# Window attention, quantised convolution with batch norm, residual convolutions and MLP

A Trainium2 kernel in Tile, and a series of changes to it. Each change is traced through the code, then its result is given.

Three stages run in turn over 128 partitions, which hold eight strips of sixteen channels, and they pass the images `x1` and `y1` through DRAM. `attention_block` walks 32 row blocks of eight window groups; TensorE forms projections, scores, transposes and value products in PSUM, VectorE and ScalarE do the softmax, and a pipeline over units staggers `scores`, `turn`, `attend`, `fold` and `project`. The position rows of the next block are filled into `xw` between units, and `mlp` closes each block and stores it. `quant_conv` quantises `x1` and the weights, convolves and gathers batch-norm statistics, and `conv_tail` runs three more convolutions and a final MLP with rows of each layer staggered by one step. Semaphores are generated from the recorded reads and writes of each tile, and the slot counts of each tag bound how far the stages may run ahead.

## The inputs

The reference program's inputs, by name, type and shape:

~~~text
x: float32 [4, 16, 512, 512]
L0_conv_pos_w: float32 [16, 1, 3, 3]
L0_conv_pos_b: float32 [16]
L0_conv_alpha1: float32 [1, 1, 16]
L0_conv_beta1: float32 [1, 1, 16]
L0_conv_color1: float32 [16, 16]
L0_conv_qkv_w: float32 [48, 16]
L0_conv_qkv_b: float32 [48]
L0_conv_proj_w: float32 [16, 16]
L0_conv_proj_b: float32 [16]
L0_conv_alpha2: float32 [1, 1, 16]
L0_conv_beta2: float32 [1, 1, 16]
L0_conv_color2: float32 [16, 16]
L0_conv_fc1_w: float32 [64, 16]
L0_conv_fc1_b: float32 [64]
L0_conv_fc2_w: float32 [16, 64]
L0_conv_fc2_b: float32 [16]
L1_conv_weight: float32 [16, 16, 3, 3]
L1_conv_gamma: float32 [16]
L1_conv_beta: float32 [16]
L2_conv_w1: float32 [16, 16, 3, 3]
L2_conv_b1: float32 [16]
L2_conv_w2: float32 [16, 16, 3, 3]
L2_conv_b2: float32 [16]
L3_conv_conv_w: float32 [16, 16, 3, 3]
L3_conv_w1: float32 [128, 16]
L3_conv_b1: float32 [128]
L3_conv_w2: float32 [16, 128]
L3_conv_b2: float32 [16]
~~~

## The kernel

This version passes the check below.

~~~python
from contextlib import ExitStack
import numpy as np
import concourse.bacc as bacc
import concourse.bass as bass
import concourse.tile as tile
from concourse import bass_isa, mybir
from concourse._compat import with_exitstack
from concourse.bass_utils import run_bass_kernel_spmd
F32 = mybir.dt.float32
BF16 = mybir.dt.bfloat16
AF = mybir.ActivationFunctionType
ALU = mybir.AluOpType
AX = mybir.AxisListType
PSUM = bass.MemoryType.PSUM
DRAM = bass.MemoryType.DRAM
B, C, H, W = 4, 16, 512, 512
P = 128
HR = H // 2
WP = W + 2
NS = 8
NH, HD = 2, 8
WS = 8
T = WS * WS
HID0, HID3 = 64, 128
QP = 127.0
ROUND = 12582912.0
BN_EPS = 1e-5
ACT_MAX = 6.0
_MATS = [
    ("color1", P), ("color2", P), ("wq", P), ("wk", P), ("wv", P), ("proj", P),
    ("fc1", P), ("fc2", 32), ("w1", 2 * HID3), ("w2", 2 * 32),
    ("ident", P), ("fold", T), ("same", P),
]
_VECS = [
    ("pos_w", 9), ("pos_b", 1), ("alpha1", 1), ("beta1", 1), ("alpha2", 1),
    ("beta2", 1), ("q_b", 1), ("k_b", 1), ("v_b", 1), ("proj_b", 1), ("fc1_b", 1),
    ("fc2_b", 1), ("gamma", 1), ("beta", 1), ("l2_b1", 1), ("l2_b2", 1),
    ("l3_b1", 1), ("l3_b2", 1), ("head", 2), ("par", 2),
]
def _offsets(items):
    at, out = 0, {}
    for name, n in items:
        out[name] = slice(at, at + n)
        at += n
    return out, at
MAT_AT, N_MAT = _offsets(_MATS)
VEC_AT, N_VEC = _offsets(_VECS)
def _halves(r0, n):
    for half in range(2):
        a = max(0, half * HR + r0)
        z = min(H, half * HR + r0 + n)
        if z > a:
            yield half, a, z - a, a - half * HR - r0
def _load_rows(nc, dst, src, r0, n):
    for half, a, m, at in _halves(r0, n):
        part = dst[64 * half : 64 * half + 64]
        if at:
            nc.vector.memset(part[:, 0:at, :], 0.0)
        if at + m < n:
            nc.vector.memset(part[:, at + m : n, :], 0.0)
        nc.sync.dma_start(part[:, at : at + m, :], src[:, a : a + m, :])
def _store_rows(nc, dst, src, r0, n):
    for half in range(2):
        a = half * HR + r0
        nc.sync.dma_start(dst[:, a : a + n, :], src[64 * half : 64 * half + 64])
def _zero_outside(nc, t, rows):
    r0, n = rows
    if r0 < 0:
        nc.vector.memset(t[0:64, 0 : min(n, -r0), :], 0.0)
    if r0 + n > HR:
        nc.vector.memset(t[64:128, max(0, HR - r0) : n, :], 0.0)
def _pad_columns(nc, t):
    nc.gpsimd.memset(t[:, :, 0 : WP : WP - 1], 0.0)
@with_exitstack
def conv_chain(ctx: ExitStack, tc: tile.TileContext, x, mats, vecs, convs, out):
    nc = tc.nc
    const = ctx.enter_context(tc.tile_pool(name="const", bufs=1))
    dram = ctx.enter_context(tc.tile_pool(name="dram", bufs=1, space=DRAM))
    x1 = dram.tile([B * C, H, W], F32, name="x1")
    y1 = dram.tile([B * C, H, W], F32, name="y1")
    mat = const.tile([P, N_MAT], F32, name="mat")
    vec = const.tile([P, N_VEC], F32, name="vec")
    conv = const.tile([P, 4, 9, P], F32, name="conv")
    nc.sync.dma_start(mat, mats)
    nc.sync.dma_start(vec, vecs)
    nc.scalar.dma_start(conv, convs)
    def m(name):
        return mat[:, MAT_AT[name]]
    def v(name):
        return vec[:, VEC_AT[name]]
    peak = const.tile([P, HR // WS], F32, name="peak")
    attention_block(tc, x, x1, m, v, peak)
    scale, shift = quant_conv(tc, x1, y1, const, conv[:, 0], m, v, peak)
    conv_tail(tc, y1, out, conv, scale, shift, m, v)
@with_exitstack
def attention_block(ctx: ExitStack, tc, x, x1, m, v, peak):
    nc = tc.nc
    NB = HR // WS
    NJ = W // WS
    CJ = 8
    NC = NJ // CJ
    N = CJ * T
    V1 = C + 1
    wts = ctx.enter_context(tc.tile_pool(name="l0w", bufs=1))
    px = ctx.enter_context(tc.tile_pool(name="l0x", bufs=2))
    pa = ctx.enter_context(tc.tile_pool(name="l0a", bufs=2))
    psS = ctx.enter_context(tc.tile_pool(name="l0s", bufs=2, space=PSUM))
    psT = ctx.enter_context(tc.tile_pool(name="l0t", bufs=2, space=PSUM))
    psG = ctx.enter_context(tc.tile_pool(name="l0g", bufs=2, space=PSUM))
    def folded(name, alpha, color):
        scaled = wts.tile([P, P], F32, name=f"s_{name}")
        nc.vector.tensor_scalar(scaled, m(name), v(alpha), None, ALU.mult)
        ps = psG.tile([P, 512], F32, tag="g", name=f"pw_{name}")
        nc.tensor.matmul(ps[:, 0:P], m(color), scaled, start=True, stop=True)
        return ps[:, 0:P]
    def folded_bias(weights, rhs, bias, name):
        ps = psG.tile([P, 512], F32, tag="g", name=f"pb_{name}")
        nc.tensor.matmul(ps[:, 0:1], weights, rhs, start=True, stop=True)
        b = wts.tile([P, 1], F32, name=f"b_{name}")
        nc.vector.tensor_tensor(b, ps[:, 0:1], bias, ALU.add)
        return b
    def kept(ap, name):
        t = wts.tile([P, P], F32, name=f"w_{name}")
        nc.vector.tensor_copy(t, ap)
        return t
    wq = kept(folded("wq", "alpha1", "color1"), "q")
    wk = kept(folded("wk", "alpha1", "color1"), "k")
    fc1 = kept(folded("fc1", "alpha2", "color2"), "fc1")
    wv = wts.tile([P, 2, 4, C], F32, name="w_v")
    nc.vector.tensor_copy(
        wv, folded("wv", "alpha1", "color1").rearrange("p (g w c) -> p w g c", g=4, w=2)
    )
    qb = folded_bias(m("wq"), v("beta1"), v("q_b"), "q")
    kb = folded_bias(m("wk"), v("beta1"), v("k_b"), "k")
    vb = folded_bias(m("wv"), v("beta1"), v("v_b"), "v")
    pb = folded_bias(m("proj"), vb, v("proj_b"), "p")
    f1b = folded_bias(m("fc1")[0:32], v("beta2")[0:32], v("fc1_b"), "f1")
    qs = wts.tile([P, 2], F32, name="qs")
    nc.vector.tensor_scalar(qs, v("head"), HD**-0.5, None, ALU.mult)
    qhb = wts.tile([P, 2], F32, name="qhb")
    nc.vector.tensor_scalar(qhb, qs, qb, None, ALU.mult)
    kpb = wts.tile([P, 2], F32, name="kpb")
    nc.vector.tensor_scalar(kpb, v("par"), kb, None, ALU.mult)
    vals, outs = [], []
    for i in range(2):
        t = wts.tile([P, CJ, 4, 2 * V1], F32, name=f"vals{i}")
        nc.gpsimd.memset(t, 0.0)
        for w in range(2):
            nc.gpsimd.memset(t[64 * w : 64 * w + 64, :, :, V1 * w + C], 1.0)
        vals.append(t)
        t = wts.tile([P, CJ, NS, NH, HD], F32, name=f"outs{i}")
        nc.gpsimd.memset(t, 0.0)
        outs.append(t)
    def load(i):
        t = px.tile([P, WS + 2, WP], F32, tag="xin", name=f"xin{i}")
        _pad_columns(nc, t)
        _load_rows(nc, t[:, :, 1 : W + 1], x, i * WS - 1, WS + 2)
        return t
    def position_row(xin, xw, y):
        o = xw[:, :, y, :]
        for tap in range(9):
            dy, dx = divmod(tap, 3)
            src = xin[:, y + dy, dx : dx + W].rearrange("p (j x) -> p j x", x=WS)
            wt = v("pos_w")[:, tap : tap + 1]
            if tap == 0:
                nc.vector.tensor_scalar(o, src, wt, v("pos_b"), ALU.mult, ALU.add)
            else:
                nc.vector.scalar_tensor_tensor(o, src, wt, o, ALU.mult, ALU.add)
        src = xin[:, y + 1, 1 : 1 + W].rearrange("p (j x) -> p j x", x=WS)
        nc.vector.tensor_tensor(o, o, src, ALU.add)
    def projections(xw, i, k):
        n = f"{i}_{k}"
        xc = xw.rearrange("p j y x -> p (j y x)")[:, k * N : (k + 1) * N]
        q = pa.tile([P, CJ, NH, T], F32, tag="q", name=f"q{n}")
        kk = pa.tile([P, CJ, 2, T], F32, tag="k", name=f"k{n}")
        ps = psG.tile([P, 512], F32, tag="g", name=f"pq{n}")
        nc.tensor.matmul(ps, wq, xc, start=True, stop=True)
        for h in range(2):
            nc.scalar.activation(
                q[:, :, h, :], ps.rearrange("p (j t) -> p j t", t=T), AF.Identity,
                bias=qhb[:, h : h + 1], scale=qs[:, h : h + 1],
            )
        ps = psG.tile([P, 512], F32, tag="g", name=f"pk{n}")
        nc.tensor.matmul(ps, wk, xc, start=True, stop=True)
        for w in range(2):
            nc.vector.tensor_scalar(
                kk[:, :, w, :], ps.rearrange("p (j t) -> p j t", t=T),
                v("par")[:, w : w + 1], kpb[:, w : w + 1], ALU.mult, ALU.add,
            )
        ps = psG.tile([P, 512], F32, tag="g", name=f"pv{n}")
        for j in range(CJ):
            for w in range(2):
                nc.tensor.matmul(
                    ps[64 * w : 64 * w + 64, j * 64 : j * 64 + 64],
                    xc[:, j * T : (j + 1) * T],
                    wv[:, w].rearrange("p g c -> p (g c)"),
                    start=True, stop=True,
                )
        val = vals[k % 2]
        for w in range(2):
            half = slice(64 * w, 64 * w + 64)
            nc.scalar.copy(
                val[half].rearrange("p j g c -> p (j g) c")[:, :, V1 * w : V1 * w + C],
                ps[half].rearrange("p (a c) -> p a c", c=C),
            )
        return q, kk, val
    def scores(qkv, n, u):
        q, kk, _ = qkv
        gp, jh = u // 2, u % 2
        ps = psS.tile([P, 2, 4, 2 * T], F32, tag="s", name=f"ps{n}_{u}")
        for jj in range(4):
            for gg in range(2):
                g, j = 2 * gp + gg, 4 * jh + jj
                nc.tensor.matmul(
                    ps[:, gg, jj, :],
                    q[32 * g : 32 * g + 32, j].rearrange("p h t -> p (h t)"),
                    kk[32 * g : 32 * g + 32, j].rearrange("p w t -> p (w t)"),
                    start=True, stop=True,
                )
        flat = ps.rearrange("p g j (w t) -> p (g j w) t", t=T)
        top = pa.tile([P, 16], F32, tag="top", name=f"top{n}_{u}")
        nc.vector.tensor_reduce(top, flat, AX.X, ALU.max)
        e = pa.tile([P, 2, 4, 2 * T], F32, tag="e", name=f"e{n}_{u}", bufs=4)
        ef = e.rearrange("p g j (w t) -> p (g j w) t", t=T)
        nc.vector.tensor_tensor(
            ef, flat, top.unsqueeze(2).to_broadcast([P, 16, T]), ALU.subtract
        )
        ea = e.rearrange("p g j t -> p (g j t)")
        nc.scalar.activation(ea, ea, AF.Exp)
        return e
    def turn(e, n, u):
        ets = []
        for gg in range(2):
            pt = psT.tile([P, 4, P], F32, tag="t", name=f"pt{n}_{u}_{gg}")
            for jj in range(4):
                nc.tensor.transpose(pt[:, jj, :], e[:, gg, jj, :], m("ident"))
            et = pa.tile([P, 4, P], F32, tag="et", name=f"et{n}_{u}_{gg}", bufs=4)
            nc.scalar.copy(et, pt)
            ets.append(et)
        return ets
    def attend(val, ets, o, n, u):
        gp, jh = u // 2, u % 2
        po = psG.tile([P, 512], F32, tag="g", name=f"po{n}_{u}")
        for gg in range(2):
            for jj in range(4):
                at = (jj * 2 + gg) * 2 * V1
                nc.tensor.matmul(
                    po[:, at : at + 2 * V1], ets[gg][:, jj, :],
                    val[:, 4 * jh + jj, 2 * gp + gg, :],
                    start=True, stop=True,
                )
        po = po[:, 0 : 16 * V1].rearrange("p (j s c) -> p j s c", j=4, c=V1)
        rec = pa.tile([P, 4, 4], F32, tag="rec", name=f"rec{n}_{u}")
        nc.vector.reciprocal(rec, po[:, :, :, C])
        for h in range(2):
            half = slice(64 * h, 64 * h + 64)
            nc.vector.tensor_tensor(
                o[half, 4 * jh : 4 * jh + 4, 4 * gp : 4 * gp + 4, h, :],
                po[half, :, :, h * HD : (h + 1) * HD],
                rec[half].unsqueeze(3).to_broadcast([64, 4, 4, HD]),
                ALU.mult,
            )
    def fold(o, n):
        po = psG.tile([P, 512], F32, tag="g", name=f"pc{n}")
        for j in range(CJ):
            nc.tensor.matmul(
                po[:, j * T : (j + 1) * T],
                o[:, j].rearrange("p s h d -> p (s h d)"), m("fold"),
                start=True, stop=True,
            )
        oc = pa.tile([P, N], F32, tag="oc", name=f"oc{n}")
        nc.scalar.copy(oc, po)
        return oc
    def project(xw, oc, n, k):
        pp = psG.tile([P, 512], F32, tag="g", name=f"pp{n}")
        nc.tensor.matmul(pp, m("proj"), oc, start=True, stop=True)
        xc = xw.rearrange("p j y x -> p (j y x)")[:, k * N : (k + 1) * N]
        nc.vector.scalar_tensor_tensor(xc, pp, pb, xc, ALU.add, ALU.add)
    def mlp_hidden(xw, n, k, g):
        xc = xw.rearrange("p j y x -> p (j y x)")[:, k * N : (k + 1) * N]
        ph = psT.tile([P, 4, P], F32, tag="t", name=f"ph{n}_{g}")
        ph = ph.rearrange("p a b -> p (a b)")
        nc.tensor.matmul(
            ph, fc1[32 * g : 32 * g + 32], xc[32 * g : 32 * g + 32], start=True, stop=True
        )
        hid = pa.tile([P, N], F32, tag="hid", name=f"hid{n}_{g}", bufs=3)
        nc.scalar.activation(hid, ph, AF.Gelu, bias=f1b)
        return hid
    def mlp_out(xw, xo, pf, n, k):
        xc = xw[:, k * CJ : (k + 1) * CJ]
        f = pa.tile([P, N], F32, tag="oc", name=f"f{n}")
        nc.scalar.activation(f, pf, AF.Identity, bias=v("fc2_b"))
        nc.gpsimd.tensor_tensor(
            xo[:, :, k * CJ * WS : (k + 1) * CJ * WS].rearrange(
                "p y (j x) -> p j y x", x=WS
            ),
            f.rearrange("p (j y x) -> p j y x", y=WS, x=WS), xc, ALU.add,
        )
    def mlp(xw, i):
        xo = px.tile([P, WS, W], F32, tag="xo", name=f"xo{i}", bufs=1)
        hids, todo = [], [(k, g) for k in range(NC) for g in range(4)]
        for t in range(len(todo) + 1):
            if t < len(todo):
                k, g = todo[t]
                hids.append(mlp_hidden(xw, f"{i}_{k}", k, g))
            if t:
                k, g = todo[t - 1]
                if g == 0:
                    pf = psG.tile([P, 512], F32, tag="g", name=f"pf{i}_{k}")
                nc.tensor.matmul(
                    pf[32 * g : 32 * g + 32], m("fc2"), hids.pop(0), start=True, stop=True
                )
                if g == 3:
                    mlp_out(xw, xo, pf, f"{i}_{k}", k)
        nc.vector.tensor_reduce(
            peak[:, i : i + 1], xo, AX.XY, ALU.max, apply_absolute_value=True
        )
        _store_rows(nc, x1, xo, i * WS, WS)
    def unit(at):
        i, rest = divmod(at, NC * 4)
        k, u = divmod(rest, 4)
        return i, k, u, f"{i}_{k}"
    NU = NB * NC * 4
    POSITION_AT = [(k, 2) for k in range(1, 7)] + [(6, 3), (7, 0)]
    xin, xws, qkvs, es, ets, ocs = {0: load(0)}, {}, {}, {}, {}, {}
    def position(i, y):
        if i < NB:
            if y == 0:
                xws[i] = px.tile([P, NJ, WS, WS], F32, tag="xw", name=f"xw{i}")
            position_row(xin[i], xws[i], y)
    for y in range(WS):
        position(0, y)
    qkvs[0, 0] = projections(xws[0], 0, 0)
    for at in range(NU + 6):
        if at < NU:
            i, k, u, n = unit(at)
            if (k, u) == (0, 0) and i + 1 < NB:
                xin[i + 1] = load(i + 1)
            es[at] = scores(qkvs[i, k], n, u)
            if u == 2 and at + 2 < NU:
                ii, kk, _, _ = unit(at + 2)
                qkvs[ii, kk] = projections(xws[ii], ii, kk)
        if 0 <= at - 2 < NU:
            _, _, u, n = unit(at - 2)
            ets[at - 2] = turn(es.pop(at - 2), n, u)
        if 0 <= at - 3 < NU:
            i, k, u, n = unit(at - 3)
            attend(qkvs[i, k][2], ets.pop(at - 3), outs[k % 2], n, u)
        if 0 <= at - 4 < NU and (at - 4) % 4 == 3:
            i, k, _, n = unit(at - 4)
            ocs[i, k] = fold(outs[k % 2], n)
        if 0 <= at - 5 < NU and (at - 5) % 4 == 3:
            i, k, _, n = unit(at - 5)
            project(xws[i], ocs.pop((i, k)), n, k)
            del qkvs[i, k]
            if k == NC - 1:
                mlp(xws.pop(i), i)
        if at < NU:
            i, k, u, _ = unit(at)
            for y, when in enumerate(POSITION_AT):
                if when == (k, u):
                    position(i + 1, y)
@with_exitstack
def quant_conv(ctx: ExitStack, tc, x1, y1, const, wconv, m, v, peak):
    nc = tc.nc
    R = 8
    one = ctx.enter_context(tc.tile_pool(name="l1c", bufs=1))
    rows = ctx.enter_context(tc.tile_pool(name="l1r", bufs=2))
    ps = ctx.enter_context(tc.tile_pool(name="l1p", bufs=4, space=PSUM))
    def step_of(columns, name):
        most = one.tile([P, 1], F32, name=f"most_{name}")
        nc.vector.tensor_reduce(most, columns, AX.X, ALU.max, apply_absolute_value=True)
        every = one.tile([P, 1], F32, name=f"every_{name}")
        nc.gpsimd.partition_all_reduce(every, most, P, bass_isa.ReduceOp.max)
        step = one.tile([P, 1], F32, name=f"step_{name}")
        nc.vector.tensor_scalar(step, every, 1.0 / QP, None, ALU.mult)
        inv = one.tile([P, 1], F32, name=f"inv_{name}")
        nc.vector.reciprocal(inv, step)
        return step, inv
    def quantise(out, t, inv):
        nc.vector.tensor_scalar(t, t, inv, ROUND, ALU.mult, ALU.add)
        nc.vector.tensor_scalar(t, t, ROUND + QP, ROUND - QP, ALU.min, ALU.max)
        nc.vector.tensor_scalar(out, t, ROUND, None, ALU.subtract)
    sx, ix = step_of(peak, "x")
    wf = one.tile([P, 9 * P], F32, name="wf")
    nc.vector.tensor_copy(wf, wconv.rearrange("p t o -> p (t o)"))
    sw, iw = step_of(wf, "w")
    wq = one.tile([P, 9, P], BF16, name="wq")
    quantise(wq.rearrange("p t o -> p (t o)"), wf, iw)
    stats = one.tile([P, HR, 6], F32, name="stats")
    def load(u):
        at = R - 2 if u == 0 else 0
        t = rows.tile([P, R, W], F32, tag="x", name=f"lx{u}")
        _load_rows(nc, t[:, at:R, :], x1, R * u - R + 1 + at, R - at)
        q = rows.tile([P, R, WP], BF16, tag="q", name=f"lq{u}", bufs=3)
        _pad_columns(nc, q)
        f = t[:, at:R, :]
        quantise(q[:, at:R, 1 : W + 1], f, ix)
        return q
    tiles = {0: load(0)}
    for t in range(HR // R):
        tiles[t + 1] = load(t + 1)
        y = rows.tile([P, R, W], F32, tag="y", name=f"ly{t}")
        for r in range(0, R, 2):
            p = ps.tile([P, 2, W], F32, tag="p", name=f"lp{t}_{r}")
            for tap in range(9):
                dy, dx = divmod(tap, 3)
                for rr in range(2):
                    u, at = divmod(r + rr + dy - 1 + R - 1, R)
                    nc.tensor.matmul(
                        p[:, rr], wq[:, tap], tiles[t + u][:, at, dx : dx + W],
                        start=tap == 0, stop=tap == 8,
                    )
            nc.scalar.copy(y[:, r : r + 2, :], p)
            for rr in range(2):
                nc.vector.bn_stats(stats[:, t * R + r + rr, :], y[:, r + rr, :])
        _store_rows(nc, y1, y, t * R, R)
        del tiles[t]
    def over_strips(col, name):
        p = ps.tile([P, 2, W], F32, tag="p", name=f"pm_{name}")
        nc.tensor.matmul(p[:, 0, 0:1], m("same"), col, start=True, stop=True)
        t = one.tile([P, 1], F32, name=f"os_{name}")
        nc.vector.tensor_scalar(t, p[:, 0, 0:1], 1.0 / NS, None, ALU.mult)
        return t
    def mul(a, b, name):
        t = one.tile([P, 1], F32, name=f"mul_{name}")
        nc.vector.tensor_tensor(t, a, b, ALU.mult)
        return t
    own = one.tile([P, 2], F32, name="own")
    nc.vector.bn_aggr(own, stats.rearrange("p r s -> p (r s)"))
    mean = over_strips(own[:, 0:1], "mean")
    off = one.tile([P, 1], F32, name="off")
    nc.vector.tensor_tensor(off, own[:, 0:1], mean, ALU.subtract)
    spread = one.tile([P, 1], F32, name="spread")
    nc.vector.scalar_tensor_tensor(spread, off, off, own[:, 1:2], ALU.mult, ALU.add)
    var = over_strips(spread, "var")
    s = mul(sx, sw, "s")
    var = mul(mul(var, s, "v1"), s, "v2")
    nc.vector.tensor_scalar(var, var, BN_EPS, None, ALU.add)
    nc.scalar.activation(var, var, AF.Sqrt)
    inv = one.tile([P, 1], F32, name="inv")
    nc.vector.reciprocal(inv, var)
    inv = mul(inv, v("gamma"), "inv")
    scale = const.tile([P, 1], F32, name="scale")
    nc.vector.tensor_tensor(scale, inv, s, ALU.mult)
    shift = const.tile([P, 1], F32, name="shift")
    ms = mul(mean, scale, "ms")
    nc.vector.tensor_tensor(shift, v("beta"), ms, ALU.subtract)
    return scale, shift
@with_exitstack
def conv_tail(ctx: ExitStack, tc, y1, out, conv, scale, shift, m, v):
    nc = tc.nc
    R, RZ = 2, 8
    Z0 = -3
    NT = (HR - 2 * Z0) // R
    NZ = -(-(HR + 6) // RZ)
    ld = ctx.enter_context(tc.tile_pool(name="l3l", bufs=2))
    act = ctx.enter_context(tc.tile_pool(name="l3a", bufs=2))
    psC = ctx.enter_context(tc.tile_pool(name="l3c", bufs=2, space=PSUM))
    psH = ctx.enter_context(tc.tile_pool(name="l3h", bufs=2, space=PSUM))
    psO = ctx.enter_context(tc.tile_pool(name="l3o", bufs=2, space=PSUM))
    zt, ht, xt, yt = {}, {}, {}, {}
    def load_z(u):
        r0 = Z0 + RZ * u
        n = min(RZ, HR + 3 - r0)
        y = ld.tile([P, RZ, W], F32, tag="y", name=f"zy{u}")
        _load_rows(nc, y[:, 0:n, :], y1, r0, n)
        z = act.tile([P, RZ, WP], F32, tag="z", name=f"z{u}", bufs=3)
        _pad_columns(nc, z)
        zi = z[:, 0:n, 1 : W + 1]
        nc.scalar.activation(zi, y[:, 0:n, :], AF.Relu, bias=shift, scale=scale)
        nc.vector.tensor_scalar(zi, zi, ACT_MAX, None, ALU.min)
        _zero_outside(nc, z, (r0, n))
        zt[u] = z
    def z_row(r):
        u, at = divmod(r - Z0, RZ)
        return zt[u][:, at, :]
    def row_of(tiles, first):
        def row(r):
            t, at = divmod(r - first, R)
            return tiles[t][:, at, :]
        return row
    h_row = row_of(ht, Z0 - 1)
    x_row = row_of(xt, Z0 - 2)
    def convolve(layer, row, rows, name):
        p = psC.tile([P, R, W], F32, tag="c", name=name)
        for tap in range(9):
            dy, dx = divmod(tap, 3)
            for r in rows:
                nc.tensor.matmul(
                    p[:, r - rows[0]], conv[:, layer, tap],
                    row(r + dy - 1)[:, dx : dx + W],
                    start=tap == 0, stop=tap == 8,
                )
        return p[:, 0 : len(rows)]
    def step_rows(first, t, low, high):
        return [r for r in range(first + R * t, first + R * t + R) if low <= r <= high]
    def part(t, first, step, rows):
        at = rows[0] - (first + R * step)
        return t[:, at : at + len(rows), :]
    def conv1(t):
        rows = step_rows(Z0 - 1, t, -2, HR + 1)
        if not rows:
            return
        h = act.tile([P, R, WP], F32, tag="h", name=f"h{t}", bufs=4)
        _pad_columns(nc, h)
        ht[t] = h
        p = convolve(1, z_row, rows, f"c1_{t}")
        ho = part(h, Z0 - 1, t, rows)
        nc.scalar.activation(ho[:, :, 1 : W + 1], p, AF.Relu, bias=v("l2_b1"))
        _zero_outside(nc, ho, (rows[0], len(rows)))
    def conv2(t):
        rows = step_rows(Z0 - 2, t, -1, HR)
        if not rows:
            return
        xo = act.tile([P, R, WP], F32, tag="x", name=f"x{t}", bufs=5)
        _pad_columns(nc, xo)
        xt[t] = xo
        p = convolve(2, h_row, rows, f"c2_{t}")
        u, at = divmod(rows[0] - Z0, RZ)
        z = zt[u][:, at : at + len(rows), 1 : W + 1]
        xi = part(xo, Z0 - 2, t, rows)
        nc.vector.scalar_tensor_tensor(
            xi[:, :, 1 : W + 1], p, v("l2_b2"), z, ALU.add, ALU.add
        )
        _zero_outside(nc, xi, (rows[0], len(rows)))
    def conv3(t):
        rows = step_rows(Z0 - 3, t, 0, HR - 1)
        if not rows:
            return
        y = act.tile([P, R, W], F32, tag="y", name=f"y{t}", bufs=3)
        yt[t] = y
        p = convolve(3, x_row, rows, f"c3_{t}")
        nc.vector.tensor_copy(part(y, Z0 - 3, t, rows), p)
    def mlp(t):
        rows = step_rows(Z0 - 3, t, 0, HR - 1)
        if not rows:
            return
        o = act.tile([P, R, W], F32, tag="o", name=f"o{t}", bufs=3)
        jobs = [(r, g, w) for r in range(len(rows)) for w in range(2) for g in range(4)]
        hid = []
        w1 = m("w1").rearrange("p (w n) -> p w n", w=2)
        w2 = m("w2").rearrange("p (w n) -> p w n", w=2)
        for a in range(len(jobs) + 1):
            if a < len(jobs):
                r, g, w = jobs[a]
                quad = slice(32 * g, 32 * g + 32)
                ph = psH.tile([P, W], F32, tag="h", name=f"ph{t}_{a}")
                nc.tensor.matmul(
                    ph, w1[quad, w], yt[t][quad, r, :], start=True, stop=True
                )
                hd = act.tile([P, W], F32, tag="hid", name=f"hid{t}_{a}", bufs=4)
                nc.scalar.activation(hd, ph, AF.Relu, bias=v("l3_b1"))
                hid.append(hd)
            if a:
                r, g, w = jobs[a - 1]
                if (g, w) == (0, 0):
                    po = psO.tile([P, W], F32, tag="o", name=f"po{t}_{r}")
                nc.tensor.matmul(
                    po[32 * g : 32 * g + 32], w2[:, w], hid.pop(0),
                    start=w == 0, stop=w == 1,
                )
                if (g, w) == (3, 1):
                    nc.vector.scalar_tensor_tensor(
                        o[:, r, :], po, v("l3_b2"), x_row(rows[r])[:, 1 : W + 1],
                        ALU.add, ALU.add,
                    )
        _store_rows(nc, out, o[:, 0 : len(rows)], rows[0], len(rows))
    load_z(0)
    for t in range(NT + 3):
        if t % 4 == 0 and t // 4 + 1 < NZ:
            load_z(t // 4 + 1)
        if t < NT:
            conv1(t)
        if 0 <= t - 1 < NT:
            conv2(t - 1)
        if 0 <= t - 2 < NT:
            conv3(t - 2)
        if 0 <= t - 3:
            mlp(t - 3)
def _strips(a):
    return np.tile(np.asarray(a).reshape(C), NS)[:, None]
def _diagonal(a, n):
    k, mm = a.shape
    out = np.zeros((n, k, n, mm), a.dtype)
    for s in range(n):
        out[s, :, s, :] = a
    return out.reshape(n * k, n * mm)
def _pack(a):
    qkv_w = a["L0_conv_qkv_w"].reshape(3, C, C)
    qkv_b = a["L0_conv_qkv_b"].reshape(3, C)
    fc1 = _diagonal(a["L0_conv_fc1_w"].T, 2)
    pair1 = _diagonal(a["L3_conv_w1"].T, 2)
    w2 = a["L3_conv_w2"].T
    pair2 = np.zeros((HID3, 2, 2, C), np.float32)
    for w in range(2):
        pair2[:, w, w, :] = w2
    channel = np.arange(P) % C
    parts = {
        "color1": _diagonal(a["L0_conv_color1"], NS),
        "color2": _diagonal(a["L0_conv_color2"], NS),
        "wq": _diagonal(qkv_w[0].T, NS),
        "wk": _diagonal(qkv_w[1].T, NS),
        "wv": _diagonal(qkv_w[2].T, NS),
        "proj": _diagonal(a["L0_conv_proj_w"].T, NS),
        "fc1": np.tile(fc1, (4, 1)),
        "fc2": _diagonal(a["L0_conv_fc2_w"].T, 2),
        "w1": np.tile(pair1, (4, 1)),
        "w2": pair2.reshape(HID3, 64),
        "ident": np.eye(P, dtype=np.float32),
        "fold": np.tile(np.eye(T, dtype=np.float32), (2, 1)),
        "same": (channel[:, None] == channel[None, :]).astype(np.float32),
        "pos_w": np.tile(a["L0_conv_pos_w"].reshape(C, 9), (NS, 1)),
        "pos_b": _strips(a["L0_conv_pos_b"]),
        "alpha1": _strips(a["L0_conv_alpha1"]),
        "beta1": _strips(a["L0_conv_beta1"]),
        "alpha2": _strips(a["L0_conv_alpha2"]),
        "beta2": _strips(a["L0_conv_beta2"]),
        "q_b": _strips(qkv_b[0]),
        "k_b": _strips(qkv_b[1]),
        "v_b": _strips(qkv_b[2]),
        "proj_b": _strips(a["L0_conv_proj_b"]),
        "fc1_b": np.tile(a["L0_conv_fc1_b"], 2)[:, None],
        "fc2_b": _strips(a["L0_conv_fc2_b"]),
        "gamma": _strips(a["L1_conv_gamma"]),
        "beta": _strips(a["L1_conv_beta"]),
        "l2_b1": _strips(a["L2_conv_b1"]),
        "l2_b2": _strips(a["L2_conv_b2"]),
        "l3_b1": a["L3_conv_b1"][:, None],
        "l3_b2": _strips(a["L3_conv_b2"]),
        "head": (channel[:, None] // HD == np.arange(2)).astype(np.float32),
        "par": (np.arange(P)[:, None] // C % 2 == np.arange(2)).astype(np.float32),
    }
    mats = np.concatenate([parts[name] for name, _ in _MATS], axis=1)
    vecs = np.concatenate([parts[name] for name, _ in _VECS], axis=1)
    convs = np.zeros((NS, C, 4, 9, NS, C), np.float32)
    names = ("L1_conv_weight", "L2_conv_w1", "L2_conv_w2", "L3_conv_conv_w")
    for i, name in enumerate(names):
        taps = a[name].transpose(1, 2, 3, 0).reshape(C, 9, C)
        for s in range(NS):
            convs[s, :, i, :, s, :] = taps
    return {
        "x": a["x"].reshape(B * C, H, W),
        "mats": mats,
        "vecs": vecs,
        "convs": convs.reshape(P, 4, 9, P),
    }
def kernel(**inputs):
    arrays = _pack({name: np.asarray(a) for name, a in inputs.items()})
    nc = bacc.Bacc("TRN2", target_bir_lowering=False, num_devices=1)
    args, fed = [], {}
    for name, a in arrays.items():
        fed[f"in_{name}_dram"] = np.ascontiguousarray(a)
        dt = mybir.dt.from_np(a.dtype)
        args.append(
            nc.dram_tensor(f"in_{name}_dram", a.shape, dt, kind="ExternalInput").ap()
        )
    out = nc.dram_tensor("out_dram", (B * C, H, W), F32, kind="ExternalOutput").ap()
    with tile.TileContext(nc) as tc:
        conv_chain(tc, *args, out)
    r = run_bass_kernel_spmd(nc, [fed], core_ids=[0])
    return r.results[0]["out_dram"].reshape(B, C, H, W)
~~~

## The check

Each version is built for the chip and then run in the instruction-level simulator with its race detector on. The run must end, and the outputs must be finite and agree with the reference within bounds. A version can fail by a data race (a PSUM bank conflict among them), a semaphore race, a deadlock, NaN or inf, wrong values, a read of memory that it has not written, or a refusal by the build. The simulator fills memory that was never written with NaN and refuses most reads of bytes that still belong to an earlier tile. Tile gives a tile its slot at its first write; tiles of one tag take their slots in the order in which the code first writes them, while other ready work may be reordered; a deadlock over slots is found when the kernel is built.

## Change 1, to the kernel above

~~~diff
--- before.py
+++ after.py
@@ -321,7 +321,6 @@
         k, u = divmod(rest, 4)
         return i, k, u, f"{i}_{k}"
     NU = NB * NC * 4
-    POSITION_AT = [(k, 2) for k in range(1, 7)] + [(6, 3), (7, 0)]
     xin, xws, qkvs, es, ets, ocs = {0: load(0)}, {}, {}, {}, {}, {}
     def position(i, y):
         if i < NB:
@@ -357,9 +356,10 @@
                 mlp(xws.pop(i), i)
         if at < NU:
             i, k, u, _ = unit(at)
-            for y, when in enumerate(POSITION_AT):
-                if when == (k, u):
-                    position(i + 1, y)
+            if k >= 1 and u == 2:
+                position(i + 1, k - 1)
+            if (k, u) == (6, 3):
+                position(i + 1, 7)
 @with_exitstack
 def quant_conv(ctx: ExitStack, tc, x1, y1, const, wconv, m, v, peak):
     nc = tc.nc
~~~

The `POSITION_AT` table is removed, and the calls of `position` for the next block are now placed by two conditions on `k` and `u` at the end of each unit. Two things are to be checked: whether all eight rows of `xws[i + 1]` are written before `projections` reads them for window group 0, and whether the `xw` slot is released by `mlp` before row 0 is written.

The new conditions place row `k - 1` at unit `(k, 2)` for `k` from 1 to 7, and row 7 at `(6, 3)`. In block 0, rows 0 to 5 and 7 of `xws[1]` are written by the end of `(6, 3)`, and row 6 at the end of the loop body of `(7, 2)`. There `at` is 30, `u == 2`, and `at + 2` is unit `(1, 0, 0)`, so `qkvs[ii, kk] = projections(xws[ii], ii, kk)` stands higher in that same body. Its matmul with `wq` reads columns 0 to 511 of the flattened tile: eight windows of 64 elements, of which elements 48 to 55 are row 6. The read precedes the write in the code, so the recorded dependency makes the write wait for the read.

The `xw` tag has two slots. `xw2` takes the slot of `xw0`, which `mlp` reads at `at` 36, and its row 0 comes at 38, so the release holds.

What fails is the first place: the projection of block 1, group 0, reads 64 of its 512 columns in `xw1` before anything has written them.

Verdict: it reads memory that it has not written, or goes out of bounds.

Result: the version read memory that it had not written, or went out of bounds.

~~~text
RuntimeError: Attempt to read data for sbuf tensor xw1_546 (id: 67) accessed memory that's partially uninitialized
~~~

## Change 2, to the kernel above

~~~diff
--- before.py
+++ after.py
@@ -220,7 +220,7 @@
         flat = ps.rearrange("p g j (w t) -> p (g j w) t", t=T)
         top = pa.tile([P, 16], F32, tag="top", name=f"top{n}_{u}")
         nc.vector.tensor_reduce(top, flat, AX.X, ALU.max)
-        e = pa.tile([P, 2, 4, 2 * T], F32, tag="e", name=f"e{n}_{u}", bufs=4)
+        e = pa.tile([P, 2, 4, 2 * T], F32, tag="e", name=f"e{n}_{u}", bufs=3)
         ef = e.rearrange("p g j (w t) -> p (g j w) t", t=T)
         nc.vector.tensor_tensor(
             ef, flat, top.unsqueeze(2).to_broadcast([P, 16, T]), ALU.subtract
@@ -228,24 +228,20 @@
         ea = e.rearrange("p g j t -> p (g j t)")
         nc.scalar.activation(ea, ea, AF.Exp)
         return e
-    def turn(e, n, u):
-        ets = []
+    def attend(qkv, e, o, n, u):
+        val = qkv[2]
+        gp, jh = u // 2, u % 2
+        po = psG.tile([P, 512], F32, tag="g", name=f"po{n}_{u}")
         for gg in range(2):
             pt = psT.tile([P, 4, P], F32, tag="t", name=f"pt{n}_{u}_{gg}")
             for jj in range(4):
                 nc.tensor.transpose(pt[:, jj, :], e[:, gg, jj, :], m("ident"))
-            et = pa.tile([P, 4, P], F32, tag="et", name=f"et{n}_{u}_{gg}", bufs=4)
+            et = pa.tile([P, 4, P], F32, tag="et", name=f"et{n}_{u}_{gg}", bufs=3)
             nc.scalar.copy(et, pt)
-            ets.append(et)
-        return ets
-    def attend(val, ets, o, n, u):
-        gp, jh = u // 2, u % 2
-        po = psG.tile([P, 512], F32, tag="g", name=f"po{n}_{u}")
-        for gg in range(2):
             for jj in range(4):
                 at = (jj * 2 + gg) * 2 * V1
                 nc.tensor.matmul(
-                    po[:, at : at + 2 * V1], ets[gg][:, jj, :],
+                    po[:, at : at + 2 * V1], et[:, jj, :],
                     val[:, 4 * jh + jj, 2 * gp + gg, :],
                     start=True, stop=True,
                 )
@@ -260,7 +256,7 @@
                 rec[half].unsqueeze(3).to_broadcast([64, 4, 4, HD]),
                 ALU.mult,
             )
-    def fold(o, n):
+    def project(xw, o, n, k):
         po = psG.tile([P, 512], F32, tag="g", name=f"pc{n}")
         for j in range(CJ):
             nc.tensor.matmul(
@@ -270,8 +266,6 @@
             )
         oc = pa.tile([P, N], F32, tag="oc", name=f"oc{n}")
         nc.scalar.copy(oc, po)
-        return oc
-    def project(xw, oc, n, k):
         pp = psG.tile([P, 512], F32, tag="g", name=f"pp{n}")
         nc.tensor.matmul(pp, m("proj"), oc, start=True, stop=True)
         xc = xw.rearrange("p j y x -> p (j y x)")[:, k * N : (k + 1) * N]
@@ -296,7 +290,33 @@
             ),
             f.rearrange("p (j y x) -> p j y x", y=WS, x=WS), xc, ALU.add,
         )
-    def mlp(xw, i):
+    xin = load(0)
+    xw = px.tile([P, NJ, WS, WS], F32, tag="xw", name="xw0")
+    for y in range(WS):
+        position_row(xin, xw, y)
+    for i in range(NB):
+        xw_next = None
+        if i + 1 < NB:
+            xin = load(i + 1)
+            xw_next = px.tile([P, NJ, WS, WS], F32, tag="xw", name=f"xw{i + 1}")
+        qkv = projections(xw, i, 0)
+        for k in range(NC):
+            n = f"{i}_{k}"
+            o = outs[k % 2]
+            qkv_next = None
+            e = scores(qkv, n, 0)
+            for u in range(4):
+                e_next = None
+                if u + 1 < 4:
+                    e_next = scores(qkv, n, u + 1)
+                elif k + 1 < NC:
+                    qkv_next = projections(xw, i, k + 1)
+                attend(qkv, e, o, n, u)
+                e = e_next
+            project(xw, o, n, k)
+            if xw_next is not None:
+                position_row(xin, xw_next, k)
+            qkv = qkv_next
         xo = px.tile([P, WS, W], F32, tag="xo", name=f"xo{i}", bufs=1)
         hids, todo = [], [(k, g) for k in range(NC) for g in range(4)]
         for t in range(len(todo) + 1):
@@ -316,50 +336,7 @@
             peak[:, i : i + 1], xo, AX.XY, ALU.max, apply_absolute_value=True
         )
         _store_rows(nc, x1, xo, i * WS, WS)
-    def unit(at):
-        i, rest = divmod(at, NC * 4)
-        k, u = divmod(rest, 4)
-        return i, k, u, f"{i}_{k}"
-    NU = NB * NC * 4
-    POSITION_AT = [(k, 2) for k in range(1, 7)] + [(6, 3), (7, 0)]
-    xin, xws, qkvs, es, ets, ocs = {0: load(0)}, {}, {}, {}, {}, {}
-    def position(i, y):
-        if i < NB:
-            if y == 0:
-                xws[i] = px.tile([P, NJ, WS, WS], F32, tag="xw", name=f"xw{i}")
-            position_row(xin[i], xws[i], y)
-    for y in range(WS):
-        position(0, y)
-    qkvs[0, 0] = projections(xws[0], 0, 0)
-    for at in range(NU + 6):
-        if at < NU:
-            i, k, u, n = unit(at)
-            if (k, u) == (0, 0) and i + 1 < NB:
-                xin[i + 1] = load(i + 1)
-            es[at] = scores(qkvs[i, k], n, u)
-            if u == 2 and at + 2 < NU:
-                ii, kk, _, _ = unit(at + 2)
-                qkvs[ii, kk] = projections(xws[ii], ii, kk)
-        if 0 <= at - 2 < NU:
-            _, _, u, n = unit(at - 2)
-            ets[at - 2] = turn(es.pop(at - 2), n, u)
-        if 0 <= at - 3 < NU:
-            i, k, u, n = unit(at - 3)
-            attend(qkvs[i, k][2], ets.pop(at - 3), outs[k % 2], n, u)
-        if 0 <= at - 4 < NU and (at - 4) % 4 == 3:
-            i, k, _, n = unit(at - 4)
-            ocs[i, k] = fold(outs[k % 2], n)
-        if 0 <= at - 5 < NU and (at - 5) % 4 == 3:
-            i, k, _, n = unit(at - 5)
-            project(xws[i], ocs.pop((i, k)), n, k)
-            del qkvs[i, k]
-            if k == NC - 1:
-                mlp(xws.pop(i), i)
-        if at < NU:
-            i, k, u, _ = unit(at)
-            for y, when in enumerate(POSITION_AT):
-                if when == (k, u):
-                    position(i + 1, y)
+        xw = xw_next
 @with_exitstack
 def quant_conv(ctx: ExitStack, tc, x1, y1, const, wconv, m, v, peak):
     nc = tc.nc
~~~

The unit-by-unit pipeline becomes nested loops over `i`, `k` and `u`, with `turn` merged into `attend`, `fold` into `project`, `mlp` inlined, and `e` and `et` given three slots. Two things are to be checked: whether `e`, `et` and `psG` slots are released before later first writes need them, and whether `position_row` fills `xw_next` before the next block's `projections` reads it.

`scores` writes one `e` per unit, and `scores(qkv, n, u + 1)` stands before `attend(qkv, e, o, n, u)`. Numbering units straight through, the first write of tile s follows `attend` of unit s-2, and its slot belonged to tile s-3, whose eight transposes stand earlier still. Each `et` is read by the four matmuls right behind its copy, so a fourth `et` finds them already issued in code order. In the loops the two `psG` slots serve `pq`, `pk`, `pv`, `po`, `pc`, `pp` and `pf`; in code order each is last read before the next is first written. Every slot wait points backwards in the code, so no circle closes.

`NC` is 64 // 8 = 8, so `position_row(xin, xw_next, k)` writes rows 0 to 7, tap 0 covering each whole row. `xw = xw_next` and the next `projections(xw, i, 0)` follow them. Row 0 of `xw_next` comes after group 0 of block i, and the last readers of the tile two blocks back stand in the MLP of block i-1.

Verdict: it passes the check.

Result: the version passed the check.

## Change 3, to the kernel above

~~~diff
--- before.py
+++ after.py
@@ -220,7 +220,7 @@
         flat = ps.rearrange("p g j (w t) -> p (g j w) t", t=T)
         top = pa.tile([P, 16], F32, tag="top", name=f"top{n}_{u}")
         nc.vector.tensor_reduce(top, flat, AX.X, ALU.max)
-        e = pa.tile([P, 2, 4, 2 * T], F32, tag="e", name=f"e{n}_{u}", bufs=4)
+        e = pa.tile([P, 2, 4, 2 * T], F32, tag="e", name=f"e{n}_{u}", bufs=3)
         ef = e.rearrange("p g j (w t) -> p (g j w) t", t=T)
         nc.vector.tensor_tensor(
             ef, flat, top.unsqueeze(2).to_broadcast([P, 16, T]), ALU.subtract
~~~

The `e` tile in `scores` gets three slots instead of four, while `turn` still runs two units behind `scores`. Two things are to be checked: whether `turn` for the unit three earlier comes before the first write of `e` that takes its slot, and whether the `psT` and `et` slots that `turn` needs come free without waiting on that write.

Iteration `at` runs `es[at] = scores(qkvs[i, k], n, u)` and then `turn(es.pop(at - 2), n, u)`. The subtract in `scores` is the first write of tile `at`, and with three slots it takes the one of tile `at - 3`. That tile was passed to `turn` in iteration `at - 1`, so its eight transposes stand before this write. Between the two calls, tiles `at - 2`, `at - 1` and `at` are alive, which is exactly three.

`turn` for unit `at - 3` writes two `pt` tiles into the two `psT` slots, and each is freed by `nc.scalar.copy(et, pt)`. The `ph` tiles of `mlp` share that tag, and the Gelu that frees each one stands in an earlier iteration. The two `et` tiles take, out of four slots, the pair made by `turn` for unit `at - 5`; `attend` read that pair in iteration `at - 2`. None of these releases reads tile `at` or anything computed from it. The subtract waits on the transposes, they wait only on earlier code, and the chain ends without a circle.

Verdict: it passes the check.

Result: the version passed the check.
